# A change to a kernel

A Trainium2 kernel in Tile for eight cores. Each change is traced through the code before it is run; then its result is given, and at the end why.

## The inputs

From the reference program:

~~~python
kernel_name = 'mk_seq_preln_d1_jaxref_r8_a8c573'
_drawn_inputs = setup_float32
def setup_float32(seed: int=0):
    np.random.seed(seed)
    _w = jnp.asarray
    def _L0_attn_setup():
        import jax, jax.numpy as jnp
        import numpy as np
        B, T, E, H = (2, 256, 128, 16)
        D = E // H
        key = jax.random.key(0)
        k = jax.random.split(key, 6)
        return {'x': jax.random.normal(k[0], (B, T, E), dtype=jnp.float32), 'w_att_val': jax.random.normal(k[1], (H, D, D), dtype=jnp.float32) * (6.0 / D) ** 0.5, 'wv_w': jax.random.normal(k[2], (E, E), dtype=jnp.float32) * E ** (-0.5), 'wv_b': jnp.zeros((E,), dtype=jnp.float32), 'out_w': jax.random.normal(k[3], (E, E), dtype=jnp.float32) * E ** (-0.5), 'out_b': jnp.zeros((E,), dtype=jnp.float32)}
    _L0_attn_in = _L0_attn_setup()
    def _L0_ffn_setup():
        import jax, jax.numpy as jnp
        import numpy as np
        B, T, C, E, K, CAP, H = (8, 256, 128, 8, 2, 512, 512)
        key = jax.random.key(0)
        ks = jax.random.split(key, 6)
        s = 0.02
        return {'x': jax.random.normal(ks[0], (B, T, C), jnp.float32), 'rw1': s * jax.random.normal(ks[1], (C, H), jnp.float32), 'rb1': jnp.zeros((H,), jnp.float32), 'rw2': s * jax.random.normal(ks[2], (H, E), jnp.float32), 'rb2': jnp.zeros((E,), jnp.float32), 'ew1': s * jax.random.normal(ks[3], (E, C, H), jnp.float32), 'eb1': jnp.zeros((E, H), jnp.float32), 'ew2': s * jax.random.normal(ks[4], (E, H, C), jnp.float32), 'eb2': jnp.zeros((E, C), jnp.float32)}
    _L0_ffn_in = _L0_ffn_setup()
    _d = {'L0_attn_x': _L0_attn_in['x'], 'L0_attn_w_att_val': _L0_attn_in['w_att_val'], 'L0_attn_wv_w': _L0_attn_in['wv_w'], 'L0_attn_wv_b': _L0_attn_in['wv_b'], 'L0_attn_out_w': _L0_attn_in['out_w'], 'L0_attn_out_b': _L0_attn_in['out_b'], 'L0_ffn_rw1': _L0_ffn_in['rw1'], 'L0_ffn_rb1': _L0_ffn_in['rb1'], 'L0_ffn_rw2': _L0_ffn_in['rw2'], 'L0_ffn_rb2': _L0_ffn_in['rb2'], 'L0_ffn_ew1': _L0_ffn_in['ew1'], 'L0_ffn_eb1': _L0_ffn_in['eb1'], 'L0_ffn_ew2': _L0_ffn_in['ew2'], 'L0_ffn_eb2': _L0_ffn_in['eb2']}
    _x0 = _d['L0_attn_x']
    _d['L0_attn_x'] = jax.random.normal(jax.random.fold_in(jax.random.key(0), 1), (8, 512, 128), dtype=_x0.dtype)
    del _x0
    return _d
def setup_float32(seed=0):
    import zlib
    import numpy as np
    out = dict(_drawn_inputs(seed))
    spreads = {'L0_attn_wv_b': (0.0, 0.1),
     'L0_attn_out_b': (0.0, 0.1),
     'L0_ffn_rb1': (0.0, 0.1),
     'L0_ffn_rb2': (0.0, 0.1),
     'L0_ffn_eb1': (0.0, 0.757),
     'L0_ffn_eb2': (0.0, 0.1)}
    factors = {'L0_ffn_ew1': 2.693}
    for name, (base, spread) in spreads.items():
        noise = np.random.default_rng([zlib.crc32(name.encode()), seed]).standard_normal(out[name].shape)
        drawn = base * np.exp(spread * noise) if base else spread * noise
        out[name] = jnp.asarray(drawn.astype(out[name].dtype))
    for name, factor in factors.items():
        out[name] = (out[name] * factor).astype(out[name].dtype)
    return out
def setup_inputs():
    return {k: jnp.asarray(v).astype(jnp.bfloat16) for k, v in setup_float32(0).items()}
~~~

## The kernel

This version passes the check below.

~~~python
import numpy as np
import ml_dtypes
import concourse.bass as bass
import concourse.tile as tile
from concourse import mybir
from concourse.replica_groups import get_dma_mask_from_physical
from concourse.libnrt import CoreAddress, logical_to_physical_core_id
BF = mybir.dt.bfloat16
F32 = mybir.dt.float32
AF = mybir.ActivationFunctionType
OP = mybir.AluOpType
PSUM = bass.MemoryType.PSUM
def input_shard_spec():
    return {"L0_attn_x": (("core_a", "core_b", "hbm"), None, None)}
def kernel(tc, ins, outs):
    nc = tc.nc
    out = outs[0]
    x_d = ins["L0_attn_x"]
    NCH, NH, D, E, NE, HID = 4, 16, 8, 128, 8, 512
    cmat = np.zeros((128, 256), np.float32)
    cmat[:, 0:128] = np.eye(128)
    cmat[:, 128:256] = np.triu(np.ones((128, 128)), 1)
    cmat_d = nc.inline_tensor(cmat.astype(ml_dtypes.bfloat16), name="cmat")
    rk = np.zeros((8, 8, 128), np.float32)
    for p in range(8):
        rk[p, :p, :] = 1.0
    rk_d = nc.inline_tensor(rk, name="rankmask")
    RZ_MIN, RZ_MAX = 1e-30, 1e25
    ALL_OK = int(np.float32(2 * 128 * NCH * NH).view(np.int32))
    SCALE = 1.0 / float(np.sqrt(8.0))
    groups = [list(range(8))]
    with (
        tc.tile_pool(name="const", bufs=1) as cp,
        tc.tile_pool(name="pp", bufs=14) as pp,
        tc.tile_pool(name="hp", bufs=4) as hp,
        tc.tile_pool(name="wk", bufs=2) as wk,
        tc.tile_pool(name="sc", bufs=5, space=PSUM) as scp,
        tc.tile_pool(name="zp", bufs=1, space=PSUM) as zp,
        tc.tile_pool(name="mp", bufs=1, space=PSUM) as mp,
        tc.tile_pool(name="op", bufs=1, space=PSUM) as op_,
    ):
        xt = cp.tile([128, NCH, E], BF, name="xt")
        cm = cp.tile([128, 256], BF, name="cm")
        wbd = cp.tile([128, 4, 128], BF, name="wbd")
        wvn = cp.tile([128, 128], BF, name="wvn")
        won = cp.tile([128, 128], BF, name="won")
        wvb = cp.tile([128, 1], BF, name="wvb")
        outb = cp.tile([1, 128], BF, name="outb")
        rb2b = cp.tile([128, NE], BF, name="rb2b")
        wraw = cp.tile([128, 9, HID], BF, name="wraw")
        wlast = cp.tile([128, 9, HID], BF, name="wlast")
        w1 = cp.tile([128, 9, HID], BF, name="w1")
        w2 = cp.tile([128, NE, 4, E], BF, name="w2")
        rw2 = cp.tile([128, 4, NE], BF, name="rw2")
        b2b = cp.tile([128, NE, E], BF, name="b2b")
        rmask = cp.tile([8, 128], F32, name="rmask")
        ident, tri = cm[:, 0:128], cm[:, 128:256]
        rw1_d, ew1_d = ins["L0_ffn_rw1"], ins["L0_ffn_ew1"]
        xpad = cp.tile([128, NCH, NH, 32], BF, name="xpad")
        nc.gpsimd.memset(wbd[:].bitcast(mybir.dt.uint32), 0)
        nc.gpsimd.memset(xpad[:].bitcast(mybir.dt.uint32), 0)
        nc.gpsimd.memset(xpad[:, :, :, 8:9], 1.0)
        nc.sync.dma_start(out=xt[:], in_=x_d.rearrange("b (p c) e -> p (b c) e", c=NCH))
        nc.scalar.dma_start(out=cm[:], in_=cmat_d[:])
        nc.scalar.dma_start(out=wvn[:], in_=ins["L0_attn_wv_w"][:, :])
        watt = ins["L0_attn_w_att_val"].rearrange("(g j) d e -> j d g e", j=4)
        for j in range(4):
            nc.sync.dma_start(out=wbd[32 * j:32 * j + 8, :, 32 * j:32 * j + 8], in_=watt[j])
        nc.sync.dma_start(out=won[:], in_=ins["L0_attn_out_w"][:, :])
        nc.sync.dma_start(out=wvb[:], in_=ins["L0_attn_wv_b"].rearrange("(p o) -> p o", o=1))
        nc.sync.dma_start(out=outb[:], in_=ins["L0_attn_out_b"].rearrange("(o e) -> o e", o=1))
        nc.sync.dma_start(out=wraw[:, 0, :], in_=rw1_d[:, :])
        nc.sync.dma_start(out=wlast[:, 0, :], in_=rw1_d[127:128, :].broadcast_to([128, HID]))
        nc.sync.dma_start(out=wraw[:, 1:9, :], in_=ew1_d.rearrange("e c h -> c e h"))
        nc.sync.dma_start(
            out=wlast[:, 1:9, :],
            in_=ew1_d[:, 127:128, :].rearrange("e c h -> c e h").broadcast_to([128, NE, HID]),
        )
        nc.sync.dma_start(out=rw2[:], in_=ins["L0_ffn_rw2"].rearrange("(j p) e -> p j e", p=128))
        nc.sync.dma_start(
            out=rb2b[:], in_=ins["L0_ffn_rb2"].rearrange("(o e) -> o e", o=1).broadcast_to([128, NE]))
        nc.sync.dma_start(out=w2[:], in_=ins["L0_ffn_ew2"].rearrange("e (j p) c -> p e j c", p=128))
        nc.sync.dma_start(
            out=b2b[:],
            in_=ins["L0_ffn_eb2"].rearrange("(o e) c -> o e c", o=1).broadcast_to([128, NE, E]),
        )
        nc.sync.dma_start(out=w1[127:128, 0, :], in_=ins["L0_ffn_rb1"].rearrange("(o h) -> o h", o=1))
        nc.sync.dma_start(out=w1[127:128, 1:9, :], in_=ins["L0_ffn_eb1"].rearrange("(o e) h -> o e h", o=1))
        pid = nc.sync.partition_id()
        nc.sync.dma_start(out=rmask[:], in_=rk_d[bass.ds(pid, 1)].rearrange("o r m -> (o r) m"))
        cnt_sb = cp.tile([1, 8], F32, name="cnt_sb")
        cnt_all = cp.tile([8, 8], F32, name="cnt_all")
        mine = [cp.tile([128, E], BF, name=f"mine{c}") for c in range(NCH)]
        fin2 = [cp.tile([128, 8, 2, E], BF, name=f"fin{q}") for q in range(2)]
        fin = [fin2[c // 2][:, :, c % 2, :] for c in range(NCH)]
        dgs = [cp.tile([128, NE, 128], BF, name=f"dg{c}") for c in range(NCH)]
        ones_row = cp.tile([1, 128], BF, name="ones_row")
        ones_col = cp.tile([128, 1], BF, name="ones_col")
        eps = cp.tile([128, 1], F32, name="eps")
        vaug = cp.tile([128, NCH, NH, 9], BF, name="vaug")
        x2 = [cp.tile([128, 128], BF, name=f"x2_{i}") for i in range(2)]
        wz = cp.tile([128, 512], BF, name="wz")
        nc.vector.memset(wz[:], 0.0)
        nc.vector.memset(eps[:], 1e-5)
        mhalf = cp.tile([128, 1], F32, name="mhalf")
        nc.vector.memset(mhalf[:], -0.5)
        nc.vector.memset(ones_row[:], 1.0)
        nc.vector.memset(ones_col[:], 1.0)
        nc.gpsimd.memset(vaug[:, :, :, 8:9], 1.0)
        for i in range(2):
            nc.gpsimd.memset(x2[i][:, 127:128], 1.0)
        nc.scalar.preload_act_table_set("natural_log_exp_and_others")
        with tc.collective(replica_groups=groups, sems=5, shared_outs=[cnt_all[:]] + [f[:] for f in fin2]) as cc, tc.manual_schedule():
            s_cnt, *s_fin = cc.sems
            st = wk.tile([128, NCH, 6], F32, name="st")
            mv = wk.tile([128, NCH, 2], F32, name="mv")
            for c in range(NCH):
                nc.vector.bn_stats(out=st[:, c, :], in_=xt[:, c, :])
            for c in range(NCH):
                nc.vector.bn_aggr(out=mv[:, c, :], in_=st[:, c, :])
            lnv = wk.tile([128, NCH], F32, name="lnv")
            rstd = wk.tile([128, NCH], F32, name="rstd")
            nc.scalar.activation(lnv[:], mv[:, :, 1], AF.Ln, bias=eps[:])
            nc.scalar.activation(rstd[:], lnv[:], AF.Exp, scale=-0.5)
            xn = cp.tile([128, NCH, E], BF, name="xn")
            nmr = wk.tile([128, NCH], F32, name="nmr")
            nc.vector.scalar_tensor_tensor(
                out=nmr[:], in0=mv[:, :, 0], scalar=-1.0, in1=rstd[:], op0=OP.mult, op1=OP.mult)
            for c in range(3, NCH):
                nc.scalar.activation(
                    xpad[:, c, :, 0:8], xt[:, c, :].rearrange("p (h d) -> p h d", d=8), AF.Identity,
                    bias=nmr[:, c:c + 1], scale=rstd[:, c:c + 1])
            for c in range(3):
                nc.vector.tensor_scalar(
                    out=xpad[:, c, :, 0:8], in0=xt[:, c, :].rearrange("p (h d) -> p h d", d=8),
                    scalar1=mv[:, c, 0:1], scalar2=rstd[:, c:c + 1], op0=OP.subtract, op1=OP.mult,
                )
            def norm_x(c):
                nc.vector.tensor_scalar(
                    out=xn[:, c, :], in0=xt[:, c, :], scalar1=mv[:, c, 0:1], scalar2=rstd[:, c:c + 1],
                    op0=OP.subtract, op1=OP.mult,
                )
            xg = cp.tile([128, 4, 512], BF, name="xg")
            xw = cp.tile([128, 4, 512], BF, name="xw")
            wvo = cp.tile([128, 256], BF, name="wvo")
            wvT, woT = wvo[:, 0:128], wvo[:, 128:256]
            xT = cp.tile([128, 512], BF, name="xT")
            xres = cp.tile([128, NCH, E], F32, name="xres")
            cb = cp.tile([128, 128], F32, name="cb")
            x1 = cp.tile([128, NCH, E], F32, name="x1")
            x2T = cp.tile([128, NCH, 128], BF, name="x2T")
            yall = cp.tile([128, NCH, NE, E], BF, name="yall")
            mask = cp.tile([128, NCH, NE], BF, name="mask")
            gate = cp.tile([128, NCH, NE], F32, name="gate")
            lsa = cp.tile([128, NCH, NE], F32, name="lsa")
            mxa = cp.tile([128, NCH, NE], F32, name="mxa")
            ob = op_.tile([128, 512], F32, name="o")
            o_r = ob[:, 0:144].rearrange("p (h d) -> p h d", d=9)
            hop_a = ob[:, 144:208].bitcast(BF)
            hop_b = ob[:, 256:384]
            hop_c = ob[:, 384:392]
            def warm(n):
                t = mp.tile([128, 512], F32, name="m")
                for _ in range(n):
                    nc.tensor.matmul(t[:], lhsT=wz[:, 0:128], rhs=wz[:], start=True, stop=True)
            def pad(n):
                t = mp.tile([128, 92], F32, name="m")
                for _ in range(n):
                    nc.tensor.matmul(t[:], lhsT=wz[:, 0:128], rhs=wz[:, 0:92], start=True, stop=True)
            def group_t(g, t):
                for c in range(NCH):
                    nc.tensor.transpose(t[:, 128 * c:128 * c + 128], xpad[:, c, 4 * g:4 * g + 4, :], ident)
                nc.vector.tensor_copy(out=xg[:, g, :], in_=t)
            def xw_chunk(c, g0, g1, pool, name, act):
                t = pool.tile([128, 4, 128], F32, name=name)
                for g in range(g0, g1):
                    nc.tensor.matmul(
                        t[:, g, :], lhsT=wbd[:, g, :], rhs=xg[:, g, 128 * c:128 * c + 128], start=True, stop=True)
                gs, cs = slice(g0, g1), slice(128 * c, 128 * c + 128)
                if act:
                    nc.scalar.activation(xw[:, gs, cs], t[:, gs, :], AF.Copy)
                else:
                    nc.vector.tensor_copy(out=xw[:, gs, cs], in_=t[:, gs, :])
            pss, pts = {}, {}
            def burst(p):
                c, g = divmod(p, 4)
                for j in range(4):
                    pss[4 * p + j] = scp.tile([128, 4, 128], F32, name="s")
                for js in ((0, 0), (1, 0), (2, 0), (0, 1), (1, 1), (2, 1), (0, 2), (1, 2), (2, 2), (3, 0),
                           (0, 3), (1, 3), (2, 3), (3, 1), (3, 2), (3, 3)):
                    j, s = js
                    nc.tensor.matmul(
                        pss[4 * p + j][:, s, :],
                        lhsT=xg[32 * j:32 * j + 32, g, 128 * s:128 * s + 128],
                        rhs=xw[32 * j:32 * j + 32, g, 128 * c:128 * c + 128],
                        start=True, stop=True,
                    )
            def expo(m):
                pt = pts[m] = pp.tile([128, 4, 128], BF, name="p")
                nc.scalar.activation(pt[:], pss.pop(m)[:], AF.Exp, scale=SCALE)
            def pv(m):
                h = m % 16
                pt = pts.pop(m)
                for s in range(4):
                    nc.tensor.matmul(
                        o_r[:, h, :], lhsT=pt[:, s, :], rhs=vaug[:, s, h, :], start=(s == 0), stop=(s == 3))
            okt = cp.tile([128, 2, NCH, NH], BF, name="okt")
            flag = cp.tile([1, 1], F32, name="flag")
            lnt = {}
            def post(c):
                rz = wk.tile([128, NH, 1], F32, name="rz")
                nc.vector.reciprocal(out=rz[:], in_=o_r[:, :, 8:9])
                nc.gpsimd.tensor_scalar(out=okt[:, 0, c, :], in0=rz[:, :, 0], scalar1=RZ_MIN, scalar2=None, op0=OP.is_ge)
                nc.gpsimd.tensor_scalar(out=okt[:, 1, c, :], in0=rz[:, :, 0], scalar1=RZ_MAX, scalar2=None, op0=OP.is_le)
                on = wk.tile([128, NH, 8], BF, name="on")
                nc.vector.tensor_tensor(out=on[:], in0=o_r[:, :, 0:8], in1=rz[:].broadcast_to([128, NH, 8]), op=OP.mult)
                yield
                nc.tensor.transpose(hop_a, on[:].rearrange("p h d -> p (h d)"), ident)
                oT = wk.tile([128, 128], BF, name="oT")
                nc.vector.tensor_copy(out=oT[:], in_=hop_a)
                yield
                nc.tensor.matmul(hop_b, lhsT=oT[:], rhs=woT[:], start=True, stop=True)
                nc.vector.tensor_tensor(out=x1[:, c, :], in0=hop_b, in1=xres[:, c, :], op=OP.add)
                if c == 3:
                    yield
                st2 = wk.tile([128, 6], F32, name="st2")
                mv2 = lnt["mv2"] = wk.tile([128, 2], F32, name="mv2")
                nc.vector.bn_stats(out=st2[:], in_=x1[:, c, :])
                nc.vector.bn_aggr(out=mv2[:], in_=st2[:])
                (nc.gpsimd if c < 3 else nc.vector).tensor_scalar(
                    out=mv2[:, 1:2], in0=mv2[:, 1:2], scalar1=1e-5, scalar2=None, op0=OP.add)
                yield
                r2 = lnt["r2"] = wk.tile([128, 1], F32, name="r2")
                nc.gpsimd.tensor_tensor(out=r2[:], in0=mv2[:, 1:2], in1=mhalf[:], op=OP.pow)
                yield
                xx = x2[c % 2]
                nc.vector.tensor_scalar(
                    out=xx[:, 0:127], in0=x1[:, c, 0:127], scalar1=mv2[:, 0:1], scalar2=r2[:],
                    op0=OP.subtract, op1=OP.mult,
                )
                yield
                nc.tensor.transpose(hop_a, xx[:], ident)
                nc.vector.tensor_copy(out=x2T[:, c, :], in_=hop_a)
                yield
                hr = wk.tile([128, 4, 128], BF, name="hr")
                if c < 3:
                    z = zp.tile([128, 4, 128], F32, name="z")
                    for j in range(4):
                        nc.tensor.matmul(z[:, j, :], lhsT=w1[:, 0, 128 * j:128 * j + 128], rhs=x2T[:, c, :], start=True, stop=True)
                    nc.vector.tensor_scalar(out=hr[:], in0=z[:], scalar1=0.0, scalar2=None, op0=OP.max)
                else:
                    for q in range(2):
                        z = scp.tile([128, 2, 128], F32, name="s")
                        for j in range(2):
                            jj = 2 * q + j
                            nc.tensor.matmul(z[:, j, :], lhsT=w1[:, 0, 128 * jj:128 * jj + 128], rhs=x2T[:, c, :], start=True, stop=True)
                        if q == 0:
                            nc.vector.tensor_scalar(out=hr[:, 0:2, :], in0=z[:], scalar1=0.0, scalar2=None, op0=OP.max)
                        else:
                            nc.scalar.activation(hr[:, 2:4, :], z[:], AF.Relu)
                yield
                for j in range(4):
                    nc.tensor.matmul(hop_c, lhsT=hr[:, j, :], rhs=rw2[:, j, :], start=(j == 0), stop=(j == 3))
                ls = lsa[:, c, :]
                nc.vector.tensor_tensor(out=ls, in0=hop_c, in1=rb2b[:], op=OP.add)
                mx = mxa[:, c, :]
                nc.vector.max(out=mx, in_=ls)
                nc.vector.tensor_scalar(out=mask[:, c, :], in0=ls, scalar1=mx[:, 1:2], scalar2=None, op0=OP.is_ge)
            def gates():
                df = wk.tile([128, NCH, NE], F32, name="df")
                nc.gpsimd.tensor_tensor(
                    out=df[:], in0=lsa[:], in1=mxa[:, :, 0:1].broadcast_to([128, NCH, NE]), op=OP.subtract)
                ex = wk.tile([128, NCH, NE], F32, name="ex")
                nc.scalar.activation(ex[:], df[:], AF.Exp)
                eg = wk.tile([128, NCH, NE], F32, name="eg")
                nc.gpsimd.tensor_tensor(out=eg[:], in0=ex[:], in1=mask[:], op=OP.mult)
                sm = wk.tile([128, NCH, 1], F32, name="sm")
                nc.vector.reduce_sum(out=sm[:], in_=eg[:], axis=mybir.AxisListType.X)
                rs = wk.tile([128, NCH, 1], F32, name="rs")
                nc.vector.reciprocal(out=rs[:], in_=sm[:])
                nc.gpsimd.tensor_tensor(
                    out=gate[:], in0=eg[:], in1=rs[:].broadcast_to([128, NCH, NE]), op=OP.mult)
            def at(t, c):
                return t[:, bass.ds(c, 1), :].rearrange("p a b -> p (a b)")
            def safe_chunk(c, hidden):
                on = wk.tile([128, NH, 8], BF, name="on")
                mxp = wk.tile([128, 128], BF, name="mxp")
                nc.vector.memset(mxp[:], 0.0)
                cs = bass.ds(c * 128, 128)
                with tc.For_i(0, 4, 1) as g:
                    gx = wk.tile([128, 512], BF, name="gx")
                    gw = wk.tile([128, 128], BF, name="gw")
                    nc.vector.tensor_copy(out=gx[:], in_=at(xg, g))
                    nc.vector.tensor_copy(out=gw[:], in_=xw[:, bass.ds(g, 1), cs].rearrange("p a b -> p (a b)"))
                    for j in range(4):
                        js = slice(32 * j, 32 * j + 32)
                        t = scp.tile([128, 512], F32, name="s")
                        nc.tensor.matmul(t[:], lhsT=gw[js, :], rhs=gx[js, :], start=True, stop=True)
                        nc.vector.reduce_max(out=mxp[:, 32 * j + 8:32 * j + 9], in_=t[:], axis=mybir.AxisListType.X)
                    t = scp.tile([128, 128], BF, name="s")
                    nc.tensor.transpose(t[:], mxp[:], ident)
                    xs = wk.tile([128, 128], BF, name="xs")
                    nc.vector.tensor_tensor(out=xs[:], in0=gw[:], in1=t[:], op=OP.subtract)
                    po = scp.tile([128, 4, 9], F32, name="s")
                    for j in range(4):
                        js = slice(32 * j, 32 * j + 32)
                        t = scp.tile([128, 4, 128], F32, name="s")
                        for s in range(4):
                            nc.tensor.matmul(
                                t[:, s, :], lhsT=gx[js, 128 * s:128 * s + 128], rhs=xs[js, :],
                                start=True, stop=True)
                        pt = pp.tile([128, 4, 128], BF, name="p")
                        nc.scalar.activation(pt[:], t[:], AF.Exp, scale=SCALE)
                        for s in range(4):
                            nc.tensor.matmul(
                                po[:, j, :], lhsT=pt[:, s, :], rhs=at(vaug[:, s], 4 * g + j),
                                start=(s == 0), stop=(s == 3))
                    rz = wk.tile([128, 4, 1], F32, name="rz4")
                    nc.vector.reciprocal(out=rz[:], in_=po[:, :, 8:9])
                    nc.vector.tensor_tensor(
                        out=on[:, bass.ds(4 * g, 4), :], in0=po[:, :, 0:8], in1=rz[:].broadcast_to([128, 4, 8]), op=OP.mult)
                t = scp.tile([128, 128], BF, name="s")
                nc.tensor.transpose(t[:], on[:].rearrange("p h d -> p (h d)"), ident)
                oT = wk.tile([128, 128], BF, name="oT")
                nc.vector.tensor_copy(out=oT[:], in_=t[:])
                t = scp.tile([128, 128], F32, name="s")
                nc.tensor.matmul(t[:], lhsT=oT[:], rhs=woT[:], start=True, stop=True)
                xc = wk.tile([128, 128], F32, name="xc")
                nc.vector.tensor_tensor(out=xc[:], in0=t[:], in1=at(xres, c), op=OP.add)
                nc.vector.tensor_copy(out=at(x1, c), in_=xc[:])
                st2 = wk.tile([128, 6], F32, name="st2")
                mv2 = lnt["mv2"]
                nc.vector.bn_stats(out=st2[:], in_=xc[:])
                nc.vector.bn_aggr(out=mv2[:], in_=st2[:])
                nc.vector.tensor_scalar(out=mv2[:, 1:2], in0=mv2[:, 1:2], scalar1=1e-5, scalar2=None, op0=OP.add)
                r2 = lnt["r2"]
                nc.gpsimd.tensor_tensor(out=r2[:], in0=mv2[:, 1:2], in1=mhalf[:], op=OP.pow)
                nc.vector.tensor_scalar(
                    out=x2[0][:, 0:127], in0=xc[:, 0:127], scalar1=mv2[:, 0:1], scalar2=r2[:],
                    op0=OP.subtract, op1=OP.mult,
                )
                t = scp.tile([128, 128], BF, name="s")
                nc.tensor.transpose(t[:], x2[0][:], ident)
                xcT = wk.tile([128, 128], BF, name="xcT")
                nc.vector.tensor_copy(out=xcT[:], in_=t[:])
                nc.vector.tensor_copy(out=at(x2T, c), in_=xcT[:])
                hh = hp.tile([128, 4, 128], BF, name="h")
                hidden(hh, w1[:, 0, :], xcT[:])
                t = scp.tile([128, NE], F32, name="s")
                for j in range(4):
                    nc.tensor.matmul(t[:], lhsT=hh[:, j, :], rhs=rw2[:, j, :], start=(j == 0), stop=(j == 3))
                ls = wk.tile([128, NE], F32, name="ls")
                mx = wk.tile([128, NE], F32, name="mx")
                nc.vector.tensor_tensor(out=ls[:], in0=t[:], in1=rb2b[:], op=OP.add)
                nc.vector.max(out=mx[:], in_=ls[:])
                nc.vector.tensor_copy(out=at(lsa, c), in_=ls[:])
                nc.vector.tensor_copy(out=at(mxa, c), in_=mx[:])
                nc.vector.tensor_scalar(out=at(mask, c), in0=ls[:], scalar1=mx[:, 1:2], scalar2=None, op0=OP.is_ge)
                with tc.For_i(0, NE, 1) as e:
                    hh = hp.tile([128, 4, 128], BF, name="h")
                    hidden(hh, at(w1, e + 1), xcT[:])
                    t = scp.tile([128, E], F32, name="s")
                    for j in range(4):
                        nc.tensor.matmul(
                            t[:], lhsT=hh[:, j, :], rhs=at(w2[:, :, j], e), start=(j == 0), stop=(j == 3))
                    nc.vector.tensor_tensor(
                        out=at(yall[:].rearrange("p c e f -> p (c e) f"), c * 8 + e), in0=t[:], in1=at(b2b, e), op=OP.add)
            def safe(n1, n2):
                def hidden(hh, w, xT_):
                    z = scp.tile([128, 4, 128], F32, name="s")
                    for j in range(4):
                        nc.tensor.matmul(z[:, j, :], lhsT=w[:, 128 * j:128 * j + 128], rhs=xT_, start=True, stop=True)
                    nc.vector.tensor_scalar(out=hh[:], in0=z[:], scalar1=0.0, scalar2=None, op0=OP.max)
                with tc.For_i(0, NCH, 1) as c:
                    safe_chunk(c, hidden)
                begun = [(c, e, y) for c, e3, y in yq for e in range(e3 - 3, e3 + 1)]
                begun += [(i // 8, i % 8, ys[i // 8]) for i in range(n2 // 4 * 4, n2)]
                begun += [(i // 8, i % 8, None) for i in range(n2, n1)]
                for c, e, y in begun:
                    hh = hp.tile([128, 4, 128], BF, name="h") if y else hhs[8 * c + e]
                    hidden(hh, w1[:, 1 + e, :], x2T[:, c, :])
                    if y:
                        for j in range(4):
                            nc.tensor.matmul(y[:, e % 4, :], lhsT=hh[:, j, :], rhs=w2[:, e, j, :], start=(j == 0), stop=(j == 3))
            hhs, ys = {}, {}
            zs = {}
            yq = []
            def l1(i, pool, name, nw=0):
                c, e = divmod(i, 8)
                z = zs[i] = pool.tile([128, 4, 128], F32, name=name)
                for _ in range(nw):
                    nc.tensor.matmul(z[:, 0:3, :], lhsT=wz[:, 0:128], rhs=wz[:, 0:384], start=True, stop=True)
                for j in range(4):
                    nc.tensor.matmul(z[:, j, :], lhsT=w1[:, 1 + e, 128 * j:128 * j + 128], rhs=x2T[:, c, :], start=True, stop=True)
            def relu(i, act):
                hh = hhs[i] = hp.tile([128, 4, 128], BF, name="h")
                if act:
                    nc.scalar.activation(hh[:], zs.pop(i)[:], AF.Relu)
                else:
                    nc.vector.tensor_scalar(out=hh[:], in0=zs.pop(i)[:], scalar1=0.0, scalar2=None, op0=OP.max)
            def l2(i, pool, name):
                c, e = divmod(i, 8)
                if e % 4 == 0:
                    ys[c] = pool.tile([128, 4, E], F32, name=name)
                hh = hhs.pop(i)
                for j in range(4):
                    nc.tensor.matmul(ys[c][:, e % 4, :], lhsT=hh[:, j, :], rhs=w2[:, e, j, :], start=(j == 0), stop=(j == 3))
                if e % 4 == 3:
                    yq.append((c, e, ys[c]))
            def yevac():
                while yq:
                    c, e, y = yq.pop(0)
                    nc.vector.tensor_tensor(out=yall[:, c, e - 3:e + 1, :], in0=y[:], in1=b2b[:, e - 3:e + 1, :], op=OP.add)
            pad(46)
            group_t(0, scp.tile([128, 512], BF, name="s")[:])
            norm_x(0)
            xw_chunk(0, 0, 1, scp, "s", True)
            group_t(1, mp.tile([128, 512], BF, name="m")[:])
            burst(0)
            expo(0)
            xw_chunk(0, 1, 2, mp, "m", False)
            expo(1)
            tw = zp.tile([128, 512], F32, name="z")
            def warm_z(n):
                for _ in range(n):
                    nc.tensor.matmul(tw[:], lhsT=wz[:, 0:128], rhs=wz[:], start=True, stop=True)
            warm_z(1)
            group_t(2, mp.tile([128, 512], BF, name="m")[:])
            group_t(3, ob[:, 128:384].bitcast(BF))
            warm_z(1)
            norm_x(1)
            norm_x(2)
            norm_x(3)
            burst(1)
            xw_chunk(0, 2, 4, mp, "m", False)
            t = zp.tile([128, 512], BF, name="z")
            for c in range(NCH):
                nc.tensor.transpose(t[:, 128 * c:128 * c + 128], xn[:, c, :], ident)
            nc.vector.tensor_copy(out=xT[:], in_=t[:])
            expo(2)
            expo(3)
            expo(4)
            expo(5)
            warm(2)
            burst(2)
            tw = zp.tile([128, 512], F32, name="z")
            warm_z(1)
            twv = ob[:, 0:128].bitcast(BF)
            nc.tensor.transpose(twv[:, 0:128], wvn[:], ident)
            nc.tensor.transpose(twv[:, 128:256], won[:], ident)
            nc.vector.tensor_copy(out=wvo[:], in_=twv)
            warm_z(1)
            t = mp.tile([128, NCH, NH, 8], F32, name="m")
            for c in range(NCH):
                nc.tensor.matmul(t[:, c, :, :], lhsT=xT[:, 128 * c:128 * c + 128], rhs=wvT[:], start=True, stop=True)
            nc.vector.tensor_copy(out=vaug[:, :, :, 0:8], in_=t[:])
            warm_z(1)
            def fold(i, eng):
                eng.tensor_tensor(
                    out=w1[0:127, i, :], in0=wraw[0:127, i, :], in1=wlast[0:127, i, :], op=OP.subtract)
            fold(0, nc.gpsimd)
            def setup_res():
                t = mp.tile([128, 128], F32, name="m")
                nc.tensor.matmul(t[:], lhsT=wvb[:].broadcast_to([128, 128]), rhs=woT[:], start=True, stop=False)
                nc.tensor.matmul(t[:], lhsT=ones_row[:], rhs=outb[:], start=False, stop=True)
                nc.vector.tensor_copy(out=cb[:], in_=t[:])
                for c in range(NCH):
                    nc.gpsimd.tensor_tensor(out=xres[:, c, :], in0=xt[:, c, :], in1=cb[:], op=OP.add)
                for i in (2, 4):
                    fold(i, nc.gpsimd)
            WARM = {13: 2, 14: 1, 15: 1, 17: 1, 19: 1, 20: 1, 22: 1, 23: 1, 24: 1, 26: 1, 28: 1, 30: 1}
            HOPS = (2, 4, 5, 7, 10, 11, 13)
            gens = {}
            n1 = n2 = 0
            due = {}
            def hops(m, only):
                for c in list(gens):
                    d = m - 16 * (c + 1)
                    if d in HOPS and not only:
                        next(gens[c], None)
            for m in range(5, 64):
                j, p = m % 4, m // 4
                hops(m, True)
                if m + 1 < 64:
                    expo(m + 1)
                if j == 1 and 2 < p + 1 < 16:
                    burst(p + 1)
                if m == 9:
                    xw_chunk(1, 0, 4, zp, "z", False)
                    for i in range(8):
                        pv(i)
                elif m > 9 and j in (0, 2):
                    pv(m - 2)
                    pv(m - 1)
                if m >= 16 and m % 16 == 0:
                    gens[m // 16 - 1] = post(m // 16 - 1)
                    next(gens[m // 16 - 1])
                for i in due.pop(m, ()):
                    relu(i, False)
                hops(m, False)
                yevac()
                if m in (15, 19, 21, 23, 25):
                    fold({15: 1, 19: 3, 21: 5, 23: 7, 25: 8}[m], nc.vector)
                if m == 11:
                    setup_res()
                if m == 24:
                    fold(6, nc.gpsimd)
                if m in (28, 30):
                    nc.gpsimd.memset(fin2[m // 30][:].bitcast(mybir.dt.uint32), 0)
                if m in (14, 18):
                    xw_chunk({14: 2, 18: 3}[m], 0, 4, zp, "z", False)
                if m in WARM:
                    warm(WARM[m])
                if j in (0, 2) and n2 < n1 - 1:
                    l2(n2, mp, "m")
                    n2 += 1
                if m % 16 in (0, 2, 5, 8, 13) and 16 * (n1 // 8 + 1) + 12 <= m:
                    l1(n1, zp, "z", {13: 1 + m // 61, 56 - 48: m // 40}.get(m % 16, 0))
                    due.setdefault(min(63, m + 1), []).append(n1)
                    n1 += 1
            for i in due.pop(63, ()):
                relu(i, False)
            gen = post(3)
            pv(62)
            pv(63)
            next(gen)
            ybank = 0
            def start_unit(act):
                nonlocal n1
                l1(n1, scp, "s")
                relu(n1, act)
                n1 += 1
            def end_unit():
                nonlocal n2, ybank
                if n2 % 4 == 0:
                    ybank ^= 1
                l2(n2, *((zp, "z") if ybank else (mp, "m")))
                n2 += 1
            start_unit(True)
            while n2 < n1 - 1:
                end_unit()
            start_unit(True)
            def count_ok():
                t = scp.tile([1, 128], F32, name="s")[:]
                nc.tensor.matmul(t, lhsT=ones_col[:], rhs=okt[:].rearrange("p a c h -> p (a c h)"), start=True, stop=True)
                nc.vector.reduce_sum(out=flag[:], in_=t, axis=mybir.AxisListType.X)
            def units(n, flush):
                for i in range(n):
                    if n1 < 24:
                        start_unit(True)
                        if i == 0 and flush:
                            yevac()
                        if n1 - n2 > 2:
                            end_unit()
            next(gen)
            units(1, False)
            next(gen)
            count_ok()
            next(gen)
            units(3, True)
            next(gen)
            unsafe = nc.values_load(flag[:].bitcast(mybir.dt.int32)[0:1, 0:1])
            with tc.If(unsafe != ALL_OK, preferred_fallthrough_block=True):
                safe(n1, n2)
            next(gen)
            units(1, True)
            next(gen)
            units(1, False)
            next(gen)
            units(1, True)
            next(gen, None)
            def unit():
                if n1 < 32:
                    start_unit(True)
                if n1 - n2 > 2 or n1 == 32:
                    end_unit()
            unit()
            gates()
            yevac()
            unit()
            cps = ob[0:1, 400:408]
            for c in range(NCH):
                nc.tensor.matmul(cps, lhsT=ones_col[:], rhs=mask[:, c, :], start=(c == 0), stop=(c == 3))
            nc.vector.tensor_copy(out=cnt_sb[:], in_=cps)
            inc = cc.remote_dma_broadcast_einops(cnt_all[:], cnt_sb[:], remote_sem=s_cnt, repeat="R p c -> S (R p) c")
            cc.wait_inc(s_cnt, inc, acquire=[cnt_all[:]])
            unit()
            yevac()
            po = ob[:, 0:32].rearrange("p (c e) -> p c e", e=8)
            for cq in range(NCH):
                nc.tensor.matmul(
                    po, lhsT=tri, rhs=mask[:, cq:cq + 1, :].broadcast_to([128, NCH, NE]), start=(cq == 0), stop=False,
                )
            for cq in range(NCH):
                for c in range(cq + 1, NCH):
                    nc.tensor.matmul(po[:, c, :], lhsT=ident, rhs=mask[:, cq, :], start=False, stop=False)
            while n1 < 25:
                unit()
                yevac()
            nc.tensor.matmul(
                po, lhsT=rmask[:], rhs=cnt_all[:].unsqueeze(1).broadcast_to([8, NCH, NE]), start=False, stop=True)
            gk = wk.tile([128, NCH, NE], F32, name="gk")
            nc.vector.scalar_tensor_tensor(out=gk[:], in0=po, scalar=512.0, in1=gate[:], op0=OP.is_lt, op1=OP.mult)
            pfs = {}
            def diag(c, act):
                for e, k in enumerate(("VVVVVVPP", "VVVVVVPP", "VVVPPPAA", "VVPAAAAA")[c]):
                    if k == "A" and act:
                        nc.scalar.activation(dgs[c][:, e, :], ident, AF.Copy, scale=gk[:, c, e:e + 1])
                    elif k != "A" and not act:
                        (nc.vector if k == "V" else nc.gpsimd).tensor_scalar(
                            out=dgs[c][:, e, :], in0=ident, scalar1=gk[:, c, e:e + 1], scalar2=None, op0=OP.mult)
            def combine(c, e0, e1):
                if e0 == 0:
                    pfs[c] = scp.tile([128, E], F32, name="s")
                for e in range(e0, e1):
                    nc.tensor.matmul(pfs[c][:], lhsT=dgs[c][:, e, :], rhs=yall[:, c, e, :], start=(e == 0), stop=(e == NE - 1))
            def result(c):
                nc.vector.tensor_tensor(out=mine[c][:], in0=pfs[c][:], in1=x1[:, c, :], op=OP.add)
            diag(0, False)
            unit()
            yevac()
            diag(1, False)
            while n1 < 32:
                unit()
            yevac()
            diag(2, False)
            diag(3, False)
            diag(2, True)
            diag(3, True)
            combine(0, 0, 8)
            result(0)
            while n2 < 32:
                unit()
            combine(1, 0, 8)
            yevac()
            result(1)
            combine(2, 0, 8)
            result(2)
            combine(3, 0, 8)
            result(3)
            for arm in tc.SwitchCoreId([mybir.EngineType.Pool], n=128):
                r = arm.logical % 8
                if r == 0:
                    total = 0
                    for q in range(1, 8):
                        sender = logical_to_physical_core_id(arm.logical + q, 0)
                        total += bin(get_dma_mask_from_physical(sender, arm.pa.phys)).count("1")
                    for c in range(NCH):
                        cc.wait_inc(s_fin[c], total, acquire=[fin[c]])
                else:
                    tp = logical_to_physical_core_id(arm.logical - r, 0)
                    tgt = CoreAddress.from_physical(tp)
                    for c in range(NCH):
                        cc.remote_dma(
                            fin[c][:, r, :], mine[c][:], remote_sem=s_fin[c],
                            pid=tgt.pnc, routing_id=tgt.rid,
                            dma_engine_mask=get_dma_mask_from_physical(arm.pa.phys, tp),
                        )
            ov = out.rearrange("b (p c) e -> p b c e", c=NCH)
            for c in range(NCH):
                nc.scalar.dma_start(out=ov[:, 0, c, :], in_=mine[c][:])
            for q in range(2):
                nc.sync.dma_start(out=ov[:, 1:8, 2 * q:2 * q + 2, :], in_=fin2[q][:, 1:8, :, :])
~~~

## The check

Each version is built for the chip and then run in the instruction-level simulator with its race detector on. The run must end, and the outputs must be finite and agree with the reference within bounds. A version can fail by a data race, a semaphore race, a deadlock, NaN or inf, wrong values, a read of memory that it has not written, or a refusal by the build. The simulator fills memory that was never written with NaN and refuses most reads of bytes that still belong to an earlier tile. Tile gives a tile its slot at its first write; tiles of one tag take their slots in the order in which the code first writes them, while other ready work may be reordered; a deadlock over slots is found when the kernel is built.

## Change 1, to the kernel above

~~~diff
--- before.py
+++ after.py
@@ -375,23 +375,28 @@
                     safe_chunk(c, hidden)
                 begun = [(c, e, y) for c, e3, y in yq for e in range(e3 - 3, e3 + 1)]
                 begun += [(i // 8, i % 8, ys[i // 8]) for i in range(n2 // 4 * 4, n2)]
-                begun += [(i // 8, i % 8, None) for i in range(n2, n1)]
+                begun += [(i // 8, i % 8, None) for i in range(n2, n1 - 1)]
                 for c, e, y in begun:
                     hh = hp.tile([128, 4, 128], BF, name="h") if y else hhs[8 * c + e]
                     hidden(hh, w1[:, 1 + e, :], x2T[:, c, :])
                     if y:
                         for j in range(4):
                             nc.tensor.matmul(y[:, e % 4, :], lhsT=hh[:, j, :], rhs=w2[:, e, j, :], start=(j == 0), stop=(j == 3))
+                layer1(n1 - 1)
             hhs, ys = {}, {}
             zs = {}
+            def layer1(i):
+                c, e = divmod(i, 8)
+                for j in range(4):
+                    nc.tensor.matmul(
+                        zs[i][:, j, :], lhsT=w1[:, 1 + e, 128 * j:128 * j + 128], rhs=x2T[:, c, :], start=True, stop=True)
             yq = []
             def l1(i, pool, name, nw=0):
                 c, e = divmod(i, 8)
                 z = zs[i] = pool.tile([128, 4, 128], F32, name=name)
                 for _ in range(nw):
                     nc.tensor.matmul(z[:, 0:3, :], lhsT=wz[:, 0:128], rhs=wz[:, 0:384], start=True, stop=True)
-                for j in range(4):
-                    nc.tensor.matmul(z[:, j, :], lhsT=w1[:, 1 + e, 128 * j:128 * j + 128], rhs=x2T[:, c, :], start=True, stop=True)
+                layer1(i)
             def relu(i, act):
                 hh = hhs[i] = hp.tile([128, 4, 128], BF, name="h")
                 if act:
@@ -557,11 +562,16 @@
             next(gen)
             count_ok()
             next(gen)
-            units(3, True)
+            units(2, True)
+            l1(n1, scp, "s")
+            n1 += 1
+            if n1 - n2 > 2:
+                end_unit()
             next(gen)
             unsafe = nc.values_load(flag[:].bitcast(mybir.dt.int32)[0:1, 0:1])
             with tc.If(unsafe != ALL_OK, preferred_fallthrough_block=True):
                 safe(n1, n2)
+            relu(n1 - 1, True)
             next(gen)
             units(1, True)
             next(gen)
~~~

### Trace

1. The hunks, in the diff's order.
 - `begun` now stops at `n1 - 1`, so unit `n1 - 1` is no longer recomputed by `hidden` into its `hhs` tile.
 - `safe` ends with `layer1(n1 - 1)`, which has four matmuls write the PSUM tile `zs[n1 - 1]`, tag "s".
 - `layer1(i)` is a new helper; it reads `w1` and `x2T` and writes `zs[i]`.
 - `l1` calls the helper in place of its own loop.
 - `units(3, True)` becomes `units(2, True)`, a bare `l1(n1, scp, "s")`, `n1 += 1` and a conditional `end_unit()`.
 - `relu(n1 - 1, True)` comes after the `tc.If`; it allocates an `hp` tile "h" and reads the "s" tile.

2. Names. `safe` calls `layer1`, which is defined further down. The call happens at `safe(n1, n2)`, long after both definitions, so the closure resolves. `layer1` needs `zs[i]`; `l1` stores `z = zs[i] = pool.tile(...)` before calling it, and `relu` pops it only after the If has been traced. In `safe`, `zs[n1 - 1]` therefore still exists. `n1 += 1` stands in the kernel body, where `n1` is an ordinary local. These close.

3. Counters. In the main loop `l1` fires at m = 29, 32, 34, 37, 40, 45, 48, 50 (units 0 to 7), then for chunk 1 at m = 53, 56, 61. That gives n1 = 11. The first `start_unit` makes 12, the drain brings n2 to 11, and the second makes n1 = 13. `units(1, False)` starts unit 13 (n1 = 14) and runs `l2(11)`, so n2 = 12. `units(2, True)` starts units 14 and 15 and runs `l2(12)` and `l2(13)`: n1 = 16, n2 = 14. The bare `l1(16)` gives n1 = 17; 17 - 14 = 3 is above 2, so `l2(14)` runs and n2 = 15. The old code reached 17 and 15 too. The dropped guard `n1 < 24` is true at 16.

4. Does any `l2` need an `hhs` entry that is now late? The one before the If is `l2(14)`, whose hidden tile was made in `units(2, True)`. Across the If, `hhs` holds only 15. After it, `relu(16, True)` fills `hhs[16]`. The next `end_unit` takes `l2(15)` and the one after takes `l2(16)`, both later. No lookup misses.

5. Does the fallback still repair every begun unit? `yevac()` in `units(2, True)` at i == 0 comes before the `l2` calls there and empties the queue that `l2(11)` filled; `l2(12..14)` does not reach e % 4 == 3. So `yq` is empty at the If. The second part of `begun` is range(12, 15): units 12, 13, 14 with the open y tile. The third is range(15, 16): unit 15, whose tile `hhs[15]` exists. Unit 16 is handled by `layer1(16)`: c = 2, e = 0, reading `x2T[:, 2, :]` after the `For_i` over chunks rewrote it through `at(x2T, c)`. The later relu then reads corrected values. With the old bound `n1`, `hhs[16]` would have been a missing key; the new bound agrees with the move.

6. If the branch is not taken, who wrote the bytes that relu reads? `l1(16)` before the If wrote all four 128-column slices, 2048 bytes per partition, a whole bank. `x2T[:, 2, :]` was written by `post(2)`, begun at m = 48 and stepped by hops through m = 61, its sixth segment included. The old code began unit 16 at this same place. The read is of written memory in either branch.

7. Can the rewrite inside the If spoil the accumulation state? Each `layer1` matmul has `start=True, stop=True`, so it overwrites its own slice. The Trainium skill's PSUM page says that a first matmul clears the bits of the whole bank and no data, so earlier slices keep their sums, and no group remains open across slices. Both writes to the tile are TensorE writes, and the skill says matmuls complete in program order. No reader stands between them.

8. Does the "s" tile held over the If starve `safe`? The pool has 5 slots. Before the If, the tiles of units 14 and 15 are freed by their relus and the one of `count_ok` by `reduce_sum`. Unit 16 keeps one slot, leaving four. In `safe_chunk` the longest-lived is `po`, alongside one score tile `t` at a time; every other `t` is evacuated before the body needs it gone. Two slots suffice for progress, and `hidden` needs one.

9. But if slots were taken strictly in rotation, would the fifth next "s" tile wait for unit 16, whose reader stands after the If? The code settles how holding works with "h": with bufs=4, the passing version held `hhs[15]` and `hhs[16]` over the If, while `safe` traced one tile in `safe_chunk`, one in the expert loop and three in `begun`, five in all. Under strict rotation the third of these would land on `hhs[15]`, read only after the If, and the build would have found a cycle. Slots therefore come from whatever is free, and one held "s" slot is skipped. The "h" side now holds one tile instead of two through the branch.

10. The "h" tile of relu 16 after the If: `hhs[15]` is live, 16 makes two, unit 17 makes three, then `l2(15)` frees one. This stays within 4.

11. Is relu ordered after whichever matmuls ran, and is there a bank conflict? The tile tracks its accesses, and Tile places the semaphores. The tile `ys[1]` already has this shape: TensorE writes it before the branch and inside it, and VectorE reads it afterwards in `yevac`. The new read differs only in being on ScalarE. `AF.Relu` from PSUM to bf16 SBUF is legal, and no other live tile shares the bank.

12. Weighing. The riskiest access is `relu(n1 - 1, True)`, reading an "s" tile that lives across the branch. The full write by `l1` closes the untaken side, `layer1(n1 - 1)` after the chunk loop closes the taken one, and four remaining slots close the starvation question. The residual doubt is over the handling of a slot held across loops within the If. The forecast is a pass.

Verdict before the run: it passes the check (chance of passing: 91 in 100).

### Result

The version deadlocked.

~~~text
concourse.bass_interp.DeadlockException: Deadlock detected!
Tile s_1461 (needed by I-1430, BassTileLoopBlock from kernel.py::374) is waiting for a slot of tag 's' (without tag= or offset=, a tile's tag is its name) of pool 'sc' (bufs=5); only 1 of that tag's slots is held (by s_1411), but this control-flow block can't start until as many are free as its body uses.
If the tiles on a line above must be live at the same time, raise bufs= for their tag or give some of them another tag.
Core 0 deadlocked waiting for tile slot s_1461 (space=PSUM, bytes=262144, tag=Some("s_sc_107")) in instruction I-1430
Core 0, ins I-1591, InstMatmult from kernel.py::372 deadlocked waiting for instruction I-1544, InstTensorCopy from kernel.py::346 to complete in instruction I-1591
Core 0, ins I-1591, InstMatmult from kernel.py::372 deadlocked waiting for instruction I-1553, InstMatmult from kernel.py::351 to start in instruction I-1591
Core 0, ins I-1591, InstMatmult from kernel.py::372 deadlocked waiting for instruction I-1430, BassTileLoopBlock from kernel.py::374 to start in instruction I-1591
Core 0, ins I-1591, InstMatmult from kernel.py::372 deadlocked waiting for instruction I-1584, InstMatmult from kernel.py::364 to start in instruction I-1591
Core 0, ins I-1592, InstMatmult from kernel.py::372 deadlocked waiting for instruction I-1544, InstTensorCopy from kernel.py::346 to complete in instruction I-1592
Core 0, ins I-1592, InstMatmult from kernel.py::372 deadlocked waiting for instruction I-1553, InstMatmult from kernel.py::351 to start in instruction I-1592
Core 0, ins I-1592, InstMatmult from kernel.py::372 deadlocked waiting for instruction I-1591, InstMatmult from kernel.py::372 to start in instruction I-1592
Core 0, ins I-1592, InstMatmult from kernel.py::372 deadlocked waiting for instruction I-1584, InstMatmult from kernel.py::364 to start in instruction I-1592
Core 0, ins I-1593, InstMatmult from
~~~

## Trying a fix

The message says that s_1461, first needed inside the loop block I-1430, waits for tag "s" of pool "sc" (bufs=5) while s_1411 holds one slot, and that the block cannot start until as many slots are free as its body uses. Four are free, so the body counts for five. s_1411 is likely the tile of unit 16: the added `l1(n1, scp, "s")` writes it before the If, and `relu(n1 - 1, True)` releases it only after. Steps 8 and 9 counted live tiles instead. The output is cut after I-1593. The held tile has to lie outside "s". Tag "z" carries the open `ys[1]` from `l2(12)`, since `ybank` is then 1; "m" was emptied by the `yevac()` in `units(2, True)` and is next wanted by `l2(16)`, after the relu. `safe` allocates neither.

~~~diff
--- before.py
+++ after.py
@@ -564,5 +564,5 @@
             next(gen)
             units(2, True)
-            l1(n1, scp, "s")
+            l1(n1, mp, "m")
             n1 += 1
             if n1 - n2 > 2:
~~~

All five "s" slots can be free when the chunk loop starts, as in the passing kernel. The new tile fills the one "m" bank, 2048 bytes per partition, between the evacuation of units 8 to 11 and `l2(16)`, so no cycle arises there. "h" holds one tile over the branch instead of two. The remaining risk is a tile written before and inside the If and read afterwards; `ys[1]` already has that shape on "z". Chance of passing: 91 in 100.

The patched version passed the check.

The run confirms that unit 16's tile can stay held over the branch in "m", with its relu still after the If; it does not show what the program does on a chip, where the patched version was not run. The patch cures the fault for the check and keeps every part of the change. It gives up a free "m" bank there: `l1(16)` now waits for the evacuation of units 8 to 11.

## Why change 1 failed

The deciding rule comes from the message: a Tile control-flow block whose body uses none of a tag's held tiles starts only when as many slots of that tag are free as its body uses, up to `bufs`, however few of those tiles are live at once. The inner loop of `safe_chunk` alone makes ten "s" tiles, so the chunk loop claims the whole pool of five. Before the change, `units(3, True)` ended unit 16 with its relu, so no "s" tile crossed the If.

On a chip. The build stops while the instructions are being ordered, so no program exists and nothing reaches a chip.

The trace in hindsight. Step 8 went wrong: "Two slots suffice for progress". It asked how many tiles must be live at once inside the loop and assumed that a loop takes slots tile by tile. Counting the tiles that the `scp.tile` lines of `safe_chunk` make (ten from four lines in the inner loop) against five slots would have shown that no "s" slot can stay held.

Step 9 argued against rotation from the "h" tag and stopped there. That tag fits a claim made before the block starts too: two tiles held, two `hp.tile` lines in the loop body, four slots. It does not show that a held slot can simply be skipped when the body takes the whole pool.

Step 11's comparison with `ys[1]` holds for ordering only. That tile has tag "z" at the If, of which `safe` allocates no tile; the patched version puts unit 16 in the same position on "m". Step 12 repeated step 8's error in "four remaining slots close the starvation question"; it named the loop doubt but left it untested. The recounts of n1, n2 and `begun` in steps 3 and 5 hold.

To carry over. When a change keeps a tile alive across a Tile `If` or `For_i` whose body uses none of that tag's held tiles, count how many tiles of that tag the body uses, up to `bufs`, and check that held slots plus that number fit the pool, since the block starts only when that many are free.
